# A change to a kernel

A Trainium2 kernel in raw Bass. Each change is traced through the code before it is run; then its result is given, and at the end why.

## The inputs

From the reference program:

~~~python
kernel_name = 'mk_adj_preln_d2_adj_r2_45198a'
_drawn_inputs = setup_inputs
def setup_inputs(seed: int=0):
    np.random.seed(seed)
    _w = jnp.asarray
    def _rec_inputs():
        import jax
        import jax.numpy as jnp
        _gk = jax.random.key(seed)
        x = -0.000929 + 1 * jax.random.normal(jax.random.fold_in(_gk, 1), (4096, 128), jnp.float32)
        _a = jax.random.bernoulli(jax.random.fold_in(_gk, 2), 0.000488281, (4096, 4096))
        _a = jnp.logical_or(_a, jnp.swapaxes(_a, -1, -2))
        _a = jnp.logical_or(_a, jnp.eye(4096, dtype=bool))
        adj = _a.astype(jnp.int32)
        return (x, adj)
    x, adj = _rec_inputs()
    def _L0_gnn_setup():
        import jax, jax.numpy as jnp
        import numpy as np
        from jax import lax
        N = 4096
        D = 128
        CHUNK = 128
        key = jax.random.key(seed)
        k1, k2 = jax.random.split(key)
        x = jax.random.normal(k1, (N, D), dtype=jnp.float32)
        adj = jax.random.randint(k2, (N, N), 0, 2, dtype=jnp.int32)
        return {'x': x, 'adj': adj}
    _L0_gnn_all = _L0_gnn_setup()
    _L0_gnn_in = {k: v for k, v in _L0_gnn_all.items() if k in ()}
    del _L0_gnn_all
    def _L1_gnn_setup():
        import jax, jax.numpy as jnp
        import numpy as np
        N = 6144
        IN_DIM = 128
        OUT_DIM = 128
        LR_SLOPE = 0.01
        NEG_INF = -9e+16
        key = jax.random.key(seed)
        k1, k2, k3, k4 = jax.random.split(key, 4)
        emb_mat = jax.random.normal(k1, (N, IN_DIM), dtype=jnp.float32)
        adj_mat = jax.random.randint(k2, (N, N), 0, 2, dtype=jnp.int32)
        W = jax.random.normal(k3, (OUT_DIM, IN_DIM), dtype=jnp.float32) * (2.0 / (IN_DIM + OUT_DIM)) ** 0.5
        a = jax.random.normal(k4, (2 * OUT_DIM, 1), dtype=jnp.float32) * (2.0 / (2 * OUT_DIM + 1)) ** 0.5
        return {'emb_mat': emb_mat, 'adj_mat': adj_mat, 'W': W, 'a': a}
    _L1_gnn_all = _L1_gnn_setup()
    _L1_gnn_in = {k: v for k, v in _L1_gnn_all.items() if k in ('W', 'a')}
    del _L1_gnn_all
    return {'x': x, 'adj': adj, 'L1_gnn_W': _L1_gnn_in['W'], 'L1_gnn_a': _L1_gnn_in['a']}
def setup_inputs(seed=0):
    import zlib
    import numpy as np
    out = dict(_drawn_inputs(seed))
    spreads = {}
    factors = {}
    for name, (base, spread) in spreads.items():
        noise = np.random.default_rng([zlib.crc32(name.encode()), seed]).standard_normal(out[name].shape)
        drawn = base * np.exp(spread * noise) if base else spread * noise
        out[name] = jnp.asarray(drawn.astype(out[name].dtype))
    for name, factor in factors.items():
        out[name] = (out[name] * factor).astype(out[name].dtype)
    return out
~~~

## The kernel

This version passes the check below. Parts that the changes do not touch are left out, as marked.

~~~python
import concourse.bass as bass
from concourse import mybir
from contextlib import ExitStack
import itertools
F32, I32 = mybir.dt.float32, mybir.dt.int32
BF16, F16 = mybir.dt.bfloat16, mybir.dt.float16
ALU = mybir.AluOpType
ACT = mybir.ActivationFunctionType
AX = mybir.AxisListType.X
P = 128
N = 4096
T = N // P
D = 128
HALF = N // 2
GROUPS = 256
BITS = N // GROUPS
LEVELS = 3
SLOTS = 16
BLOCKS = 5
EDGES = BLOCKS * P
SHARE = BLOCKS - 1
MOST = 4
GBLOCKS = SHARE * MOST + 1
E2 = EDGES + 2
ROWLEN = D + 2
EW = D + 1
NEG_SLOPE = 0.01
EPS = 1e-5
HMAX = 64.0
BIG = 1e30
MASKED = -9e16
PAIRS = T // 2
OFF = 0.375
BASE = OFF * OFF
GROUPED = (1, 1, 2, 2, 2, 2, 2, 2, 1, 1)
GROUP_PAIRS = [list(range(sum(GROUPED[:g]), sum(GROUPED[:g + 1]))) for g in range(len(GROUPED))]
GROUP_OF = [g for g, n in enumerate(GROUPED) for _ in range(n)]
BACK = {2: [0], 3: [1], 15: [12], 16: [13], 17: [14], 18: [15], **{p + 3: [p] for p in range(2, 12)}}
EARLY = 2
SQ = 2
LAST = 22
C_ID, C_TRI, C_ROW1, C_IOTA, C_G = 0, P, 2 * P, 3 * P, 3 * P + EDGES
C_PB = C_G + GROUPS
C_S = C_PB + BLOCKS * MOST
C_P1 = C_S + SLOTS
C_SHIFT = C_P1 + 1
C_TRI2 = C_SHIFT + P
C_E0 = C_TRI2 + P
C_DW = C_E0 + 1
C_DC = C_DW + P
DIAGW = GROUPS + T - 1
C_BASE = C_DC + DIAGW
CONSTS = C_BASE + MOST
# ... lines 54 to 75 left out
    def __init__(self, eng, sem):
        self.eng, self.sem, self.n, self.seen = eng, sem, 0, 0
        eng.sem_inc(sem)
        eng.sem_clear(sem)
    def did(self, ins):
        ins.then_inc(self.sem, 1)
        self.n += 1
        return self.n
    def need(self, n):
        if self.seen < n:
            self.eng.wait_ge(self.sem, n)
            self.seen = n
    def then(self, ins):
        self.need(self.did(ins))
    def wait(self):
        self.need(self.n)
def build(nc, x, adj, W, a, consts, out, h_rows, e_rows):
    ctx = ExitStack()
    with ctx:
        def sb(name, shape, dt=F32):
            return ctx.enter_context(nc.sbuf_tensor(name, shape, dt))
        def ps(name, cols):
            return ctx.enter_context(nc.psum_tensor(name, [P, cols], F32))
        def sem(name):
            return ctx.enter_context(nc.semaphore(name))
# ... lines 101 to 110 left out
        diag_c = sb("diag_c", [P, DIAGW], BF16)
        shift_w = sb("shift_w", [P, 2, P], F16)
        first_row = cst[:, C_E0:C_E0 + 1]
        tri = sb("tri", [P, P], F16)
        iota_e = sb("iota_e", [P, EDGES], F16)
        cut_w = sb("cut_w", [P, 2, P], F16)
        adj_in = sb("adj_in", [P, 2, N], I32)
        mask = sb("mask", [P, 2, 2, N], BF16)
        X = sb("X", [P, T, D])
        H = sb("H", [P, T, D])
        EN = sb("EN", [P, T, D + 2])
        G = sb("G", [P, 2, GBLOCKS, EW])
# ... lines 123 to 139 left out
        red_all = sb("red_all", [P, T, BLOCKS])
        idx = sb("idx", [P, len(GROUPED), MOST * BLOCKS], I32)
        top = sb("top", [P, MOST, SLOTS])
        keys2 = sb("keys2", [P, 2, GROUPS])
        topi = sb("topi", [P, MOST, SLOTS], I32)
        grp = sb("grp", [P, MOST, SLOTS], I32)
        powr = sb("powr", [P, LEVELS, MOST * SLOTS], I32)
        rem = sb("rem", [P, LEVELS, MOST * SLOTS])
        shf = sb("shf", [P, LEVELS, MOST * SLOTS], I32)
        cand = sb("cand", [P, MOST, LEVELS, SLOTS])
        cand2 = sb("cand2", [P, MOST, LEVELS * SLOTS])
        val = sb("val", [P, MOST, SLOTS])
        valid = sb("valid", [P, MOST, SLOTS])
        V = sb("V", [P, T, 20], F16)
        NV = sb("NV", [P, MOST, 20], F16)
        ge_s = sb("ge_s", [P, MOST, E2], F16)
        kpos = sb("kpos", [P, MOST * BLOCKS])
        onehot = sb("onehot", [P, MOST * BLOCKS, SLOTS])
        pick = sb("pick", [P, MOST * BLOCKS, SLOTS])
        lastm = sb("lastm", [P, MOST * BLOCKS])
        cut = sb("cut", [P, 2 * MOST, EDGES], BF16)
        scan = sb("scan", [P, EDGES])
        scanT = sb("scanT", [P, 2, BLOCKS, P])
        S = sb("S", [P, 2, 2, BLOCKS, P])
        agg = sb("agg", [P, 2, D])
        h1p = sb("h1p", [P, 2, D])
        h1Tp = sb("h1Tp", [P, 2, P])
        h1, h1T = h1p[:, 0, :], h1Tp[:, 0, :]
        WX = sb("WX", [P, D + 2])
        Wsb = sb("Wsb", [P, D])
        asb = sb("asb", [P, 2])
        work = adj_in[:, :, :].rearrange("p q n -> p (q n)").bitcast(F32)
        G_last = work[:, 0:(2 * SHARE + 1) * EW].rearrange("p (b d) -> p b d", d=EW)
        work = work[:, 0:12 * EDGES].rearrange("p (k q e) -> p k q e", k=6, q=2)
        z, exp_pos, exp_neg, prob = (work[:, k] for k in range(4))
        probT = work[:, 4].rearrange("p q (b d) -> p q b d", b=BLOCKS)
# ... lines 176 to 188 left out
        O = sb("O", [P, 2, D])
# ... lines 190 to 193 left out
        ones = sb("ones", [P, P])
        ones_h = sb("ones_h", [P, P], F16)
        row_in = adj_in
        hT = EN[:, :, :].rearrange("p t d -> p (t d)")[:, 0:N]
        wide = mask[:, 0, :, :].rearrange("p u n -> p (u n)").bitcast(F32)
        e_wide = adj_in[:, 1, :].bitcast(F32)
        t_all = H[:, :, :].rearrange("p t d -> p (t d)")
        by_tile = lambda buf, t: buf.rearrange("p (r t) -> p t r", t=T)[:, bass.ds(t, 1), :].rearrange("p a r -> p (a r)")
        aggT = h1T
        front_ps = ps("front_ps", 1024)
        key_ps = front_ps[:, 0:512]
        emb_ps = front_ps[:, 512:1024]
        list_ps = ps("list_ps", 512)
        gt_ps = ps("gt_ps", 1024)
        back_ps = ps("back_ps", 1024)
        seg_ps = ps("seg_ps", 512)
        LB = list_ps[:, 8:8 + 20 * BLOCKS * MOST].rearrange("p (b v) -> p b v", v=20)
        above_ps = list_ps[:, 8 + 20 * BLOCKS * MOST:8 + 20 * (BLOCKS + 1) * MOST].rearrange("p (u v) -> p u v", v=20)
        tb_ps = [back_ps, front_ps]
        seg2 = seg_ps[:, 0:2 * D].rearrange("p (u d) -> p u d", u=2)
        cst_in, x_in, w_in = sem("cst_in"), [sem(f"x_in{c}") for c in range(4)], sem("w_in")
        cst_made = sem("cst_made")
        adj_loaded = [[sem(f"adj_loaded{q}{h}") for h in range(2)] for q in range(2)]
        signed = sem("signed")
        diag_in = sem("diag_in")
        keys_made, keys_taken = sem("keys_made"), sem("keys_taken")
        counted, start_made, spans_made = sem("counted"), sem("start_made"), sem("spans_made")
        lists_made, lists_taken = sem("lists_made"), sem("lists_taken")
        idx_ready = sem("idx_ready")
        cut_made, cut_saved = sem("cut_made"), sem("cut_saved")
        gathered = [[sem(f"gathered{q}_{b}") for b in range(GBLOCKS)] for q in range(2)]
        gt_made, scanned = sem("gt_made"), sem("scanned")
        back_made, back_saved = sem("back_made"), sem("back_saved")
        ends_made, seg_made, seg_taken = sem("ends_made"), sem("seg_made"), sem("seg_taken")
        x1_stats, std1_made, rstd1_made, h1_made, h1T_made, h1T_saved = (sem("x1_stats"), sem("std1_made"), sem("rstd1_made"), sem("h1_made"), sem("h1T_made"), sem("h1T_saved"))
# ... lines 229 to 241 left out
        def settled(eng, who):
            eng.sem_inc(passed[who])
# ... lines 244 to 260 left out
        def wait(eng, s, value):
            if isinstance(value, int) and value <= 0:
                return
            eng.wait_ge(s, value)
        def span(g):
            return GROUP_PAIRS[g][0] * 2, len(GROUP_PAIRS[g]) * 2
        def closes(s):
            return next((g for g, pairs in enumerate(GROUP_PAIRS) if pairs[-1] == s), None)
        def back(s):
            return BACK.get(s, [])
        def place(t):
            g = GROUP_OF[t // 2]
            return g, t - span(g)[0]
        def rows(g, half):
            return G_last if half == 0 and g == len(GROUPED) - 1 else G[:, g % 2, :, :]
        def landed(g, b, half):
            use = lambda k, n: sum(1 for f in range(k) if f % 2 == g % 2 and b <= SHARE * span(f)[1])
            return 16 * (use(g + 1, 0) + (use(len(GROUPED), 0) if half else 0))
        def pair(buf, i, cols=slice(None)):
            return buf[:, bass.ds(i * 2, 2), cols] if len(buf.shape) == 3 else buf[:, bass.ds(i * 2, 2)]
        XC = 4
        TC = T // XC
        def flag(eng):
            eng.wait_ge(flag_made, 1)
            return eng.value_load(general[0:1, 0:1], min_val=0, max_val=1 << 20)
        def tile(buf, t, cols=slice(None)):
            return buf[:, bass.ds(t, 1), cols].rearrange("p a d -> p (a d)")
# ... lines 288 to 296 left out
            def load_half(i, u, h):
                t = i * 2 + u
                wait(sp, signed, (t - 2) * 2 + h + 1)
                sp.dma_start(adj_in[:, u, h * HALF:(h + 1) * HALF],
                             tile(adj_v, t, slice(h * HALF, (h + 1) * HALF))).then_inc(adj_loaded[u][h], 16)
            def load(i):
                for u in range(2):
                    for h in range(2):
                        load_half(i, u, h)
# ... lines 306 to 313 left out
            def step(s):
                if s + 2 < PAIRS:
                    load(s + 2)
                if s == PAIRS - 2:
                    with nc.allow_non_contiguous_dma(reason="diagonal"):
                        sp.dma_start(diag[:, :], diag_v).then_inc(diag_in, 16)
                for e in back(s - 3):
                    sp.wait_ge(emb_saved, e + 1)
                    sp.dma_start(pair(e_v, e), pair(EN, e)).then_inc(emb_stored[e % 2], 16)
# ... lines 323 to 343 left out
        def _(pool):
            pool.wait_ge(h0_stored, 16 * XC)
            def gather(table, width, half, g, blocks):
                for b in blocks:
                    k = (b // SHARE) * BLOCKS + b % SHARE if b < SHARE * span(g)[1] else span(g)[1] * BLOCKS - 1
                    pool.indirect_dma_start(out=rows(g, half)[:, b, 0:width], out_offset=None, in_=table,
                                            in_offset=bass.IndirectOffsetOnAxis(ap=idx[:, g, k:k + 1], axis=0)).then_inc(gathered[g % 2][b], 16)
            def fetch(table, width, half, g, freed):
                t0, n = span(g)
                for u in range(n):
                    if g >= 2:
                        old, m = span(g - 2)
                        pool.wait_ge(freed, old + min(u + (u == n - 1), m - 1) + 1)
                    settled(pool, "pool")
                    gather(table, width, half, g, range(SHARE * u, SHARE * (u + 1) + (u == n - 1)))
            for g in range(len(GROUPED)):
                pool.wait_ge(idx_ready, g + 1)
                if g == len(GROUPED) - 1:
                    pool.wait_ge(signed, 2 * T)
                fetch(h_rows, D, 0, g, gt_made)
            for q in range(2):
                pool.wait_ge(emb_stored[q], 16 * PAIRS // 2)
            for g in range(len(GROUPED)):
                fetch(e_rows, EW, 1, g, num_made)
        @block.scalar
        def _(act):
            def square(i, u, h):
                t = i * 2 + u
                act.wait_ge(adj_loaded[u][h], i * 16 + 16)
                wait(act, keys_made, t - 3)
                act.activation(mask[:, i % 2, u, h * HALF:(h + 1) * HALF], adj_in[:, u, h * HALF:(h + 1) * HALF], ACT.Square,
                               bias=minus_off[:, :], accum_out=tile(deg, t, slice(h, h + 1))).then_inc(signed, 1)
            def inverse(c):
                ts = slice(c * TC, (c + 1) * TC)
                act.wait_ge(stats0, c + 1)
                act.activation(std[:, ts], mv[:, ts, 1], ACT.Sqrt, bias=eps[:, :]).then_inc(std0_made, 1)
# ... lines 380 to 390 left out
            act.wait_ge(wx_ps_made, 1)
            act.activation(WX[:, :], emb_ps[:, 0:D + 2], ACT.Copy).then_inc(wx_saved, 1)
            for i in range(1, SQ):
                for u in range(2):
                    for h in range(2):
                        square(i, u, h)
            def save_scan(p, u):
                act.wait_ge(back_made, p * 2 + u + 1)
                wait(act, seg_made, p * 2 + u - 1)
                act.activation(scanT[:, u, :, :].rearrange("p b d -> p (b d)"), back_ps[:, 0:EDGES], ACT.Copy).then_inc(back_saved, 1)
            def save_cut(t):
                act.wait_ge(cut_made, t + 1)
                wait(act, scanned, t - 2 * MOST + 1)
                act.activation(cut[:, t % (2 * MOST), :], back_ps[:, 0:EDGES], ACT.Copy).then_inc(cut_saved, 1)
            def normalise(r):
                act.wait_ge(x1_stats, r + 1)
                act.activation(pair(std, r), mv1[:, :, 1], ACT.Sqrt, bias=eps[:, :]).then_inc(std1_made, 1)
                wait(act, h1T_made, r)
                for u in range(2):
                    ins = act.activation(h1p[:, u, :], tile(X, r * 2 + u), ACT.Relu, bias=nmr[:, bass.ds(r * 2 + u, 1)])
                ins.then_inc(h1_made, 1)
            def save_turned(e):
                act.wait_ge(h1T_made, e + 1)
                act.activation(h1Tp[:, :, :].rearrange("p u d -> p (u d)"), emb_ps[:, 0:2 * P], ACT.Copy).then_inc(h1T_saved, 1)
            def save_emb(e):
                act.wait_ge(emb_made, e + 1)
                act.wait_ge(rstd1_made, e + 1)
                for u in range(2):
                    ins = act.activation(tile(EN, e * 2 + u), emb_ps[:, u * (D + 2):(u + 1) * (D + 2)], ACT.Copy,
                                         scale=rstd[:, bass.ds(e * 2 + u, 1)])
                ins.then_inc(emb_saved, 1)
            def step(s):
                def squares(halves, when):
                    if when and s + SQ < PAIRS:
                        for u, h in halves:
                            square(s + SQ, u, h)
                late = s < EARLY
                ps, rs, es = back(s), back(s - 1), back(s - 2)
                cuts = range(*(lambda t0, n: (t0, t0 + n))(*span(closes(s)))) if closes(s) is not None else ()
                squares(((0, 0), (0, 1)), not late)
                if ps:
                    save_scan(ps[0], 0)
                if es:
                    save_turned(es[0])
                squares(((1, 0),), not late)
                if ps:
                    save_scan(ps[0], 1)
                squares(((1, 1),), not late)
                for p in ps[1:]:
                    save_scan(p, 0)
                    save_scan(p, 1)
                if rs:
                    normalise(rs[0])
                squares(((0, 0), (0, 1)), late)
                for t in cuts[:1]:
                    save_cut(t)
                if es:
                    save_emb(es[0])
                for t in cuts[1:]:
                    save_cut(t)
                squares(((1, 0), (1, 1)), late)
                for e in es[1:]:
                    save_turned(e)
                    save_emb(e)
                for r in rs[1:]:
                    normalise(r)
            for s in range(LAST):
                step(s)
            def mark_outside(t, u):
                if isinstance(t, int) and t >= T:
                    return
                wait(act, z_made, t - 1)
                act.activation(outside[:, u, :], iota_e[:, :], ACT.Square, bias=mid[:, bass.ds(t, 1)]).then_inc(c_out, 1)
                act.wait_ge(c_out, t + 1)
                act.activation(outside[:, u, :], outside[:, u, :], ACT.Relu, bias=reach[:, bass.ds(t, 1)], scale=BIG).then_inc(outside_made, 1)
            def tile1(t, u):
                if not isinstance(t, int) or t >= 1:
                    act.wait_ge(probT_made, t)
                    wait(act, num_made, t - 2)
                    act.activation(probT[:, 1 - u, :, :].rearrange("p b d -> p (b d)"), gt_ps[:, 0:EDGES], ACT.Copy).then_inc(probT_saved, 1)
                if not isinstance(t, int) or t < T:
                    act.wait_ge(m_made, t + 1)
                    wait(act, probs_made, t - 1)
# ... lines 474 to 484 left out
            with act.If(flag(act) > 0):
                with act.Fori(0, T) as t:
# ... lines 487 to 489 left out
                    act.wait_ge(gh1T_ps, t + 1)
                    act.activation(h1T, emb_ps[:, 0:P], ACT.Copy).then_inc(gh1T_saved, 1)
                with act.Fori(0, T) as t:
                    act.wait_ge(gmax1_made, t + 1)
                    act.activation(e_wide, e_wide, ACT.Exp, bias=neg_max[:, 0:1], accum_out=den[:, 0:1]).then_inc(gprob_made, 1)
        @block.vector
        def _(dve):
            def means(link, t):
                at = t % 4
                done = [link.did(dve.bn_stats(stat6[:, at + u, :], X[:, t + u, :])) for u in range(2)]
                for u in range(2):
                    link.need(done[u])
                    link.did(dve.bn_aggr(mv[:, t + u, :], stat6[:, at + u, :]))
            def scales(c):
                ts = slice(c * TC, (c + 1) * TC)
                dve.wait_ge(std0_made, c + 1)
                link.then(dve.reciprocal(rstd[:, ts], std[:, ts]))
                link.did(dve.scalar_tensor_tensor(nmr[:, ts], mv[:, ts, 0], -1.0, rstd[:, ts], ALU.mult, ALU.mult))
                link.wait()
                dve.sem_inc(scales0)
            def relu_norm(c):
                for t in range(c * TC, (c + 1) * TC):
                    link.did(dve.tensor_scalar(H[:, t, :], X[:, t, :], rstd[:, t:t + 1], nmr[:, t:t + 1], ALU.mult, ALU.add))
                link.wait()
                piece = H[:, c * TC:(c + 1) * TC, :].rearrange("p t d -> p (t d)")
                dve.tensor_scalar(piece, piece, 0.0, None, ALU.max).then_inc(h0_made2, 1)
            dve.memset(minus_off[:, :], -OFF)
            dve.memset(eps[:, :], EPS)
# ... lines 518 to 528 left out
                dve.tensor_scalar(code_w[:, k, :], ident, float(2 ** (k + 10)), None, ALU.mult)
            dve.tensor_copy(key_row[:, :], cst[:, C_G:C_G + GROUPS])
            dve.tensor_copy(diag_w[:, :], cst[:, C_DW:C_DW + P])
            dve.tensor_copy(diag_c[:, :], cst[:, C_DC:C_DC + DIAGW])
            dve.memset(ones_b[:, :], 1.0).then_inc(cst_made, 1)
            dve.wait_ge(cst_made, 1)
            scales(XC - 1)
            def scan_max(p, u):
                t = p * 2 + u
                dve.wait_ge(gt_made, t + 1)
                dve.wait_ge(cut_saved, t + 1)
                wait(dve, back_made, t)
                dve.tensor_tensor_scan(scan[:, :], cut[:, t % (2 * MOST), :], gt_ps[:, 0:EDGES], 0.0, ALU.add, ALU.max).then_inc(scanned, 1)
            def row_ends(p, u, part):
                lo, hi = ((0, 3), (3, BLOCKS))[part]
                last = last_row[:, bass.ds(p * 2 + u, 1), lo:hi].rearrange("p a b -> p b a").broadcast_to([P, hi - lo, P])
                dve.wait_ge(lists_taken, GROUP_OF[p] + 1)
                wait(dve, seg_made, (p - 1) * 2)
                dve.tensor_tensor(S[:, p % 2, u, lo:hi, :], row1.rearrange("p (a r) -> p a r", a=1).broadcast_to([P, hi - lo, P]),
                                  last, ALU.is_equal).then_inc(ends_made, 1)
            def inverse_std(i):
                dve.wait_ge(std1_made, i + 1)
                dve.reciprocal(pair(rstd, i), pair(std, i)).then_inc(rstd1_made, 1)
            def residual(r):
                dve.wait_ge(seg_made, r * 2 + 2)
                dve.tensor_tensor(agg[:, :, :], seg2, pair(H, r), ALU.max).then_inc(seg_taken, 1)
                yield
                wait(dve, std1_made, r)
# ... lines 557 to 571 left out
            def read_keys(s):
                ps, es = back(s), back(s - 2)
                more = itertools.chain(*(residual(r) for r in back(s - 1)))
                go = lambda: next(more, None)
                g = closes(s)
                if s < PAIRS:
                    at = (s - GROUP_PAIRS[GROUP_OF[s]][0]) * 2
                    dve.wait_ge(keys_made, s * 2 + 2)
                    link = Chain(dve, c_keys)
                    keys = [key_ps[:, u * GROUPS:(u + 1) * GROUPS] for u in range(2)]
                    m = [link.did(dve.max(top[:, at + u, 0:8], keys[u])) for u in range(2)]
                    for u in range(2):
                        link.need(m[u])
                        m[u] = link.did(dve.match_replace(keys2[:, u, :], top[:, at + u, 0:8], keys[u], -1.0))
                    link.need(m[0])
                    link.did(dve.max(top[:, at, 8:16], keys2[:, 0, :]))
                    link.need(m[1])
                    dve.sem_inc(keys_taken)
                    m = link.did(dve.max(top[:, at + 1, 8:16], keys2[:, 1, :]))
                if ps:
                    scan_max(ps[0], 0)
                if g is not None:
                    t0, n = span(g)
                    w = n * SLOTS
# ... lines 596 to 611 left out
                    link.need(m)
                    link.did(dve.tensor_reduce(rest[:, take], rem[:, LEVELS - 1, 0:w].rearrange("p (u s) -> p u s", u=n), AX, ALU.max))
                    link.need(k)
                    m = []
# ... lines 616 to 620 left out
                    for u in range(n):
                        link.need(m[u])
                        m[u] = link.did(dve.max(val[:, u, 0:8], cands[u]))
                    go()
                    for u in range(n):
# ... lines 626 to 628 left out
                    for u in range(n):
                        link.need(m[u])
                        m[u] = link.did(dve.max(val[:, u, 8:16], cand2[:, u, :]))
                    go()
                    link.wait()
# ... lines 634 to 642 left out
                    pass
                for e in es:
                    inverse_std(e)
                if ps:
                    scan_max(ps[0], 1)
                for p in ps[1:]:
                    for u in range(2):
                        scan_max(p, u)
            def spans(g):
                t0, n = span(g)
                take = slice(t0, t0 + n)
                dve.wait_ge(start_made, g + 1)
                wait(dve, cut_made, t0)
                link = Chain(dve, c_span)
                a = link.did(dve.tensor_tensor_scan(begin[:, 1:n], list_ps[:, 4:4 + n - 1], base[:, 1:n], 0.0, ALU.add, ALU.max))
                link.did(dve.tensor_copy(NV[:, 0:n, 0:19], above_ps[:, 0:n, 0:19]))
                link.need(a)
                a = link.did(dve.tensor_tensor(carry[:, 0:n], begin[:, 0:n], base[:, 0:n], ALU.subtract))
                link.need(a)
                b = link.did(dve.tensor_tensor(start[:, take], list_ps[:, 0:n], carry[:, 0:n], ALU.add))
                link.did(dve.scalar_tensor_tensor(V[:, take, 16], carry[:, 0:n], first_row, list_ps[:, 0:n], ALU.mult, ALU.add))
                link.need(b)
                for u in range(n):
                    ins = dve.tensor_scalar(ge_s[:, u, 2:E2], iota_e[:, :], start[:, t0 + u:t0 + u + 1], None, ALU.is_ge)
                    if u < n - 1:
                        link.did(ins)
                link.wait()
                ins.then_inc(spans_made, 1)
            def lists(s):
                g = closes(s)
                ends = iter([(p, u, part) for p in back(s + 1)[:1] for u in range(2) for part in range(2)])
                def fill():
                    for p, u, part in itertools.islice(ends, 1):
                        row_ends(p, u, part)
                fill()
                if g is not None:
                    t0, n = span(g)
                    dve.wait_ge(lists_made, g + 1)
                    link = Chain(dve, c_list)
                    at = slice(0, n * BLOCKS)
                    over_slots = lambda v: v.rearrange("p (b s) -> p b s", s=1).broadcast_to([P, n * BLOCKS, SLOTS])
                    flat = lambda buf: buf[:, t0:t0 + n, :].rearrange("p a b -> p (a b)")
                    link.did(dve.tensor_tensor(kpos[:, at], edge_pb[:, at], LB[:, at, 16], ALU.subtract))
                    fill()
                    link.wait()
                    link.did(dve.tensor_tensor(onehot[:, at, :], slot_iota.rearrange("p (b s) -> p b s", b=1).broadcast_to([P, n * BLOCKS, SLOTS]),
                                               over_slots(kpos[:, at]), ALU.is_equal))
                    link.did(dve.scalar_tensor_tensor(lastm[:, at], kpos[:, at], 1.0, LB[:, at, 18], ALU.add, ALU.is_equal))
                    fill()
                    link.wait()
                    link.did(dve.tensor_tensor(pick[:, at, :], onehot[:, at, :], LB[:, at, 0:SLOTS], ALU.mult))
                    link.did(dve.tensor_tensor(flat(last_row), lastm[:, at], LB[:, at, 17], ALU.mult))
                    link.wait()
                    dve.sem_inc(lists_taken)
                    link.did(dve.tensor_reduce(flat(red_all), pick[:, at, :], AX, ALU.add))
                    fill()
                    link.wait()
                    shared = red_all[:, t0 + 1:t0 + n, 0]
                    link.did(dve.tensor_tensor(shared, shared, red_all[:, t0:t0 + n - 1, SHARE], ALU.add))
                    link.wait()
                    dve.tensor_scalar(idx[:, g, at], flat(red_all), float(N // 2), float(N - 1), ALU.add, ALU.min).then_inc(idx_ready, 1)
                for p, u, part in ends:
                    row_ends(p, u, part)
            relu_norm(2)
            relu_norm(3)
            dve.memset(ge_s[:, :, 0:2], 0.0)
            dve.memset(ones[:, :], 1.0)
            dve.memset(ones_h[:, :], 1.0)
            dve.memset(cut_w[:, 0, :], -HMAX)
            dve.memset(cut_w[:, 1, :], HMAX)
            dve.tensor_copy(tri[:, :], cst[:, C_TRI:C_TRI + P])
            dve.tensor_copy(iota_e[:, :], cst[:, C_IOTA:C_IOTA + EDGES])
            dve.memset(begin[:, :], 0.0)
            dve.memset(V[:, :, 16:20], 0.0).then_inc(cst_made, 1)
# ... lines 717 to 720 left out
            def step(s):
                for p in back(s)[1:]:
                    for u in range(2):
                        for part in range(2):
                            row_ends(p, u, part)
                read_keys(s)
                if closes(s) is not None:
                    spans(closes(s))
                lists(s)
            for s in range(LAST):
# ... lines 731 to 755 left out
            link.then(dve.tensor_tensor(junk[:, 0:T], tgt, src, ALU.add))
            dve.scalar_tensor_tensor(xself[:, :], junk[:, 0:T], NEG_SLOPE, junk[:, 0:T], ALU.mult, ALU.max).then_inc(self_made, 1)
            def tile1(t, u):
                has = not isinstance(t, int)
# ... lines 760 to 805 left out
            dve.wait_ge(bad_summed, 1)
            dve.tensor_copy(general[:, :], list_ps[:, 0:1]).then_inc(flag_made, 1)
            for t in range(T + 2):
                tile1(t, t % 2)
            with dve.If(flag(dve) > 0):
# ... lines 811 to 846 left out
                with dve.Fori(0, T) as t:
# ... lines 848 to 869 left out
                    link.then(dve.reciprocal(dn[:, 1:2], den[:, 0:1]))
                    link.then(dve.tensor_scalar(num[:, 1, :], seg_ps[:, 0:D], dn[:, 1:2], 0.0, ALU.mult, ALU.max))
                    dve.wait_ge(gout_stored, t * 16 + 16)
                    link.then(dve.tensor_tensor(O[:, 0, :], num[:, 1, :], tile(X, t), ALU.add))
                    dve.sem_inc(gout_made)
        @block.tensor
        def _(pe):
            pe.wait_ge(cst_made, 1)
            pe.wait_ge(w_in, 48)
            pe.transpose(emb_ps[:, 0:D], Wsb[:, :], ident)
            pe.matmul(emb_ps[:, D:D + 1], Wsb[:, :], asb[:, 1:2], start=True, stop=True)
            pe.matmul(emb_ps[:, D + 1:D + 2], Wsb[:, :], asb[:, 0:1], start=True, stop=True).then_inc(wx_ps_made, 1)
            def codes(i, u):
                pe.wait_ge(signed, i * 4 + u * 2 + 2)
                if u == 0:
                    wait(pe, keys_taken, i)
                keys = key_ps[:, u * GROUPS:(u + 1) * GROUPS]
                pe.matmul(keys, ones_b[:, :], key_row[:, :], start=True, stop=False)
                for k in range(BITS):
                    pe.matmul(keys, code_w[:, k, :], mask[:, i % 2, u, k * GROUPS:(k + 1) * GROUPS], start=False, stop=False)
                first = T - 1 - (i * 2 + u)
                pe.matmul(keys, diag_w[:, :], diag_c[:, first:first + GROUPS], start=False, stop=True).then_inc(keys_made, 1)
            codes(0, 0)
            codes(0, 1)
            def turn_gathered(p, u):
                t = p * 2 + u
                g, v = place(t)
                wait(pe, scanned, t)
                for b in range(BLOCKS):
                    pe.wait_ge(gathered[g % 2][v * SHARE + b], landed(g, v * SHARE + b, 0))
                    ins = pe.transpose(gt_ps[:, b * P:(b + 1) * P], rows(g, 0)[:, v * SHARE + b, 0:D], ident)
                ins.then_inc(gt_made, 1)
            def turn_back(i, u):
                pe.wait_ge(scanned, i * 2 + u + 1)
                for b in range(BLOCKS):
                    ins = pe.transpose(back_ps[:, b * P:(b + 1) * P], scan[:, b * P:(b + 1) * P], ident)
                ins.then_inc(back_made, 1)
            def pick_ends(p, u):
                pe.wait_ge(back_saved, p * 2 + u + 1)
                pe.wait_ge(ends_made, p * 4 + u * 2 + 2)
                if u == 0:
                    wait(pe, seg_taken, p)
                for b in range(BLOCKS):
                    ins = pe.matmul(seg_ps[:, u * D:(u + 1) * D], S[:, p % 2, u, b, :], scanT[:, u, b, :], start=(b == 0), stop=(b == BLOCKS - 1))
                ins.then_inc(seg_made, 1)
            def cuts(g):
                t0, n = span(g)
                for u in range(n):
                    wait(pe, cut_saved, t0 + u)
                    if u == 0:
                        wait(pe, back_saved, 2 * sum(len(back(s)) for s in range(GROUP_PAIRS[g][-1] + 1)))
                    for lo, hi in ((0, 512), (512, EDGES)):
                        pe.matmul(back_ps[:, lo:hi], cut_w[:, 0, :], ge_s[:, u, lo + 2:hi + 2], start=True, stop=False)
                        ins = pe.matmul(back_ps[:, lo:hi], cut_w[:, 1, :], ge_s[:, u, lo + 1:hi + 1], start=False, stop=True)
                    ins.then_inc(cut_made, 1)
            def turn_h1(e):
                pe.wait_ge(h1_made, e + 1)
                if e == 0:
                    pe.wait_ge(wx_saved, 1)
                wait(pe, emb_saved, e)
                for u in range(2):
                    ins = pe.transpose(emb_ps[:, u * P:(u + 1) * P], h1p[:, u, :], ident)
                ins.then_inc(h1T_made, 1)
            def embed(e):
                pe.wait_ge(h1T_saved, e + 1)
                for u in range(2):
                    ins = pe.matmul(emb_ps[:, u * (D + 2):(u + 1) * (D + 2)], h1Tp[:, u, :], WX[:, :], start=True, stop=True)
                ins.then_inc(emb_made, 1)
            def starts(g):
                t0, n = span(g)
                pe.wait_ge(counted, g + 1)
                wait(pe, lists_taken, g)
                cnt_h = V[:, t0:t0 + n, 18]
                pe.matmul(list_ps[:, 0:n], tri[:, :], cnt_h, start=True, stop=True)
                pe.matmul(list_ps[:, 4:4 + n], ones_h[:, :], cnt_h, start=True, stop=True)
                pe.matmul(above_ps[:, 0:n, :], shift_w[:, 0, :], V[:, t0:t0 + n, :], start=True, stop=True)
                pe.matmul(above_ps[:, 0:n, 16], shift_w[:, 1, :], cnt_h, start=True, stop=True).then_inc(start_made, 1)
            def fill_lists(g):
                t0, n = span(g)
                pe.wait_ge(spans_made, g + 1)
                for u in range(n):
                    for b in range(BLOCKS):
                        at = 8 + 20 * (u * BLOCKS + b)
                        edges = slice(2 + b * P, 2 + (b + 1) * P)
                        pe.matmul(list_ps[:, at:at + 19], ge_s[:, u, edges], V[:, t0 + u, 0:19], start=True, stop=False)
                        ins = pe.matmul(list_ps[:, at:at + 19], ge_s[:, u, edges], NV[:, u, 0:19], start=False, stop=True)
                ins.then_inc(lists_made, 1)
            def step(s):
                ps, es, g = back(s), back(s - 2), closes(s)
                more = s + 1 < PAIRS
                if ps:
                    turn_gathered(ps[0], 0)
                if more and s >= EARLY:
                    codes(s + 1, 0)
                if ps:
                    pe.wait_ge(cut_saved, min(T, sum(span(f)[1] for f in range(len(GROUPED)) if GROUP_PAIRS[f][-1] < s)))
                    turn_back(ps[0], 0)
                if es:
                    turn_h1(es[0])
                if ps:
                    turn_gathered(ps[0], 1)
                if more and s >= EARLY:
                    codes(s + 1, 1)
                if es:
                    embed(es[0])
                if g is not None:
                    starts(g)
                if ps:
                    pick_ends(ps[0], 0)
                    turn_back(ps[0], 1)
                if g is not None:
                    fill_lists(g)
                if ps:
                    pick_ends(ps[0], 1)
                for p in ps[1:]:
                    for u in range(2):
                        turn_gathered(p, u)
                        turn_back(p, u)
                        pick_ends(p, u)
                if more and s < EARLY:
                    codes(s + 1, 0)
                    codes(s + 1, 1)
                if g is not None:
                    cuts(g)
                for e in es[1:]:
                    turn_h1(e)
                    embed(e)
            for s in range(LAST):
                step(s)
            pe.wait_ge(checked, 1)
            pe.matmul(list_ps[:, 0:1], ones[:, :], bad_row[:, :], start=True, stop=True).then_inc(bad_summed, 1)
            def targets(t):
                g, v = place(t)
                wait(pe, z_made, t - 1)
                for b in range(BLOCKS):
                    pe.wait_ge(gathered[g % 2][v * SHARE + b], landed(g, v * SHARE + b, 1))
                    ins = pe.matmul(tb_ps[t % 2][:, b * P:(b + 1) * P], rows(g, 1)[:, v * SHARE + b, D:D + 1].broadcast_to([P, P]), ident, start=True, stop=True)
                ins.then_inc(tb_made, 1)
            def turn_prob(t, u):
                pe.wait_ge(probs_made, t + 1)
                wait(pe, probT_saved, t)
                for b in range(BLOCKS):
                    ins = pe.transpose(gt_ps[:, b * P:(b + 1) * P], prob[:, u, b * P:(b + 1) * P], ident)
                ins.then_inc(probT_made, 1)
            def product(t):
                g, v = place(t)
                pe.wait_ge(probT_saved, t + 1)
                wait(pe, num_taken, t)
                for b in range(BLOCKS):
                    ins = pe.matmul(seg_ps[:, 0:D], probT[:, t % 2, b, :], rows(g, 1)[:, v * SHARE + b, 0:D], start=(b == 0), stop=(b == BLOCKS - 1))
                ins.then_inc(num_made, 1)
# ... lines 1021 to 1030 left out
            with pe.If(flag(pe) > 0):
# ... lines 1032 to 1037 left out
                with pe.Fori(0, T) as t:
                    pe.wait_ge(gh1_made, t + 1)
                    pe.transpose(emb_ps[:, 0:P], h1, ident).then_inc(gh1T_ps, 1)
                    pe.wait_ge(gh1T_saved, t + 1)
                    pe.matmul(emb_ps[:, P:P + D + 2], h1T, WX[:, :], start=True, stop=True).then_inc(gemb_ps, 1)
                    pe.wait_ge(gt_ready, t + 1)
                    pe.matmul(seg_ps[:, 0:P], zmax[:, 0:1].broadcast_to([P, P]), ident, start=True, stop=True).then_inc(gt_ps_made, 1)
                with pe.Fori(0, T) as t:
                    def product(j, first, last):
                        pe.wait_ge(gprob_ready, t * T + j + 1)
                        pe.transpose(emb_ps[:, 0:P], h1, ident).then_inc(gprobT_ps, 1)
                        pe.wait_ge(gprobT_saved, t * T + j + 1)
                        ins = pe.matmul(seg_ps[:, 0:D], h1T, tile(EN, j, slice(0, D)), start=first, stop=last)
                        if last:
                            ins.then_inc(gnum_made, 1)
# ... lines 1053 to 1056 left out
def kernel(**inputs):
# ... lines 1058 to 1065 left out
    for name, value in given.items():
        a = _np.ascontiguousarray(value)
        arrays[f"in_{name}_dram"] = a
        args.append(nc.dram_tensor(f"in_{name}_dram", a.shape, _mybir.dt.from_np(a.dtype), kind="ExternalInput").ap())
    args.append(nc.dram_tensor("out_0_dram", (N, D), _mybir.dt.float32, kind="ExternalOutput").ap())
    args.append(nc.dram_tensor("h_rows", (N, D), _mybir.dt.float32, kind="Internal").ap())
    args.append(nc.dram_tensor("e_rows", (N, ROWLEN), _mybir.dt.float32, kind="Internal").ap())
# ... lines 1073 to 1076 left out
~~~

## The check

Each version is built for the chip and then run in the instruction-level simulator with its race detector on. The run must end, and the outputs must be finite and agree with the reference within bounds. A version can fail by a data race, a semaphore race, a deadlock, NaN or inf, wrong values, a read of memory that it has not written, or a refusal by the build. The simulator fills memory that was never written with NaN and refuses most reads of bytes that still belong to an earlier tile.

## Change 1, to the kernel above

~~~diff
--- before.py
+++ after.py
@@ -152,12 +152,12 @@
         valid = sb("valid", [P, MOST, SLOTS])
         V = sb("V", [P, T, 20], F16)
         NV = sb("NV", [P, MOST, 20], F16)
-        ge_s = sb("ge_s", [P, MOST, E2], F16)
+        ge_s = sb("ge_s", [P, 2 * MOST, E2], F16)
         kpos = sb("kpos", [P, MOST * BLOCKS])
         onehot = sb("onehot", [P, MOST * BLOCKS, SLOTS])
         pick = sb("pick", [P, MOST * BLOCKS, SLOTS])
         lastm = sb("lastm", [P, MOST * BLOCKS])
-        cut = sb("cut", [P, 2 * MOST, EDGES], BF16)
+        cut = sb("cut", [P, 4, EDGES], BF16)
         scan = sb("scan", [P, EDGES])
         scanT = sb("scanT", [P, 2, BLOCKS, P])
         S = sb("S", [P, 2, 2, BLOCKS, P])
@@ -400,8 +400,8 @@
                 act.activation(scanT[:, u, :, :].rearrange("p b d -> p (b d)"), back_ps[:, 0:EDGES], ACT.Copy).then_inc(back_saved, 1)
             def save_cut(t):
                 act.wait_ge(cut_made, t + 1)
-                wait(act, scanned, t - 2 * MOST + 1)
-                act.activation(cut[:, t % (2 * MOST), :], back_ps[:, 0:EDGES], ACT.Copy).then_inc(cut_saved, 1)
+                wait(act, scanned, t - 3)
+                act.activation(cut[:, t % 4, :], back_ps[:, 0:EDGES], ACT.Copy).then_inc(cut_saved, 1)
             def normalise(r):
                 act.wait_ge(x1_stats, r + 1)
                 act.activation(pair(std, r), mv1[:, :, 1], ACT.Sqrt, bias=eps[:, :]).then_inc(std1_made, 1)
@@ -426,8 +426,11 @@
                             square(s + SQ, u, h)
                 late = s < EARLY
                 ps, rs, es = back(s), back(s - 1), back(s - 2)
-                cuts = range(*(lambda t0, n: (t0, t0 + n))(*span(closes(s)))) if closes(s) is not None else ()
-                squares(((0, 0), (0, 1)), not late)
+                nexts = back(s + 1)
+                squares(((0, 0),), not late)
+                for p in nexts:
+                    save_cut(p * 2)
+                squares(((0, 1),), not late)
                 if ps:
                     save_scan(ps[0], 0)
                 if es:
@@ -442,12 +445,10 @@
                 if rs:
                     normalise(rs[0])
                 squares(((0, 0), (0, 1)), late)
-                for t in cuts[:1]:
-                    save_cut(t)
                 if es:
                     save_emb(es[0])
-                for t in cuts[1:]:
-                    save_cut(t)
+                for p in nexts:
+                    save_cut(p * 2 + 1)
                 squares(((1, 0), (1, 1)), late)
                 for e in es[1:]:
                     save_turned(e)
@@ -538,7 +539,7 @@
                 dve.wait_ge(gt_made, t + 1)
                 dve.wait_ge(cut_saved, t + 1)
                 wait(dve, back_made, t)
-                dve.tensor_tensor_scan(scan[:, :], cut[:, t % (2 * MOST), :], gt_ps[:, 0:EDGES], 0.0, ALU.add, ALU.max).then_inc(scanned, 1)
+                dve.tensor_tensor_scan(scan[:, :], cut[:, t % 4, :], gt_ps[:, 0:EDGES], 0.0, ALU.add, ALU.max).then_inc(scanned, 1)
             def row_ends(p, u, part):
                 lo, hi = ((0, 3), (3, BLOCKS))[part]
                 last = last_row[:, bass.ds(p * 2 + u, 1), lo:hi].rearrange("p a b -> p b a").broadcast_to([P, hi - lo, P])
@@ -652,7 +653,7 @@
                 t0, n = span(g)
                 take = slice(t0, t0 + n)
                 dve.wait_ge(start_made, g + 1)
-                wait(dve, cut_made, t0)
+                wait(dve, cut_made, t0 + n - 2 * MOST)
                 link = Chain(dve, c_span)
                 a = link.did(dve.tensor_tensor_scan(begin[:, 1:n], list_ps[:, 4:4 + n - 1], base[:, 1:n], 0.0, ALU.add, ALU.max))
                 link.did(dve.tensor_copy(NV[:, 0:n, 0:19], above_ps[:, 0:n, 0:19]))
@@ -663,7 +664,7 @@
                 link.did(dve.scalar_tensor_tensor(V[:, take, 16], carry[:, 0:n], first_row, list_ps[:, 0:n], ALU.mult, ALU.add))
                 link.need(b)
                 for u in range(n):
-                    ins = dve.tensor_scalar(ge_s[:, u, 2:E2], iota_e[:, :], start[:, t0 + u:t0 + u + 1], None, ALU.is_ge)
+                    ins = dve.tensor_scalar(ge_s[:, (t0 + u) % (2 * MOST), 2:E2], iota_e[:, :], start[:, t0 + u:t0 + u + 1], None, ALU.is_ge)
                     if u < n - 1:
                         link.did(ins)
                 link.wait()
@@ -674,6 +675,7 @@
                 def fill():
                     for p, u, part in itertools.islice(ends, 1):
                         row_ends(p, u, part)
+                fill()
                 fill()
                 if g is not None:
                     t0, n = span(g)
@@ -912,16 +914,14 @@
                 for b in range(BLOCKS):
                     ins = pe.matmul(seg_ps[:, u * D:(u + 1) * D], S[:, p % 2, u, b, :], scanT[:, u, b, :], start=(b == 0), stop=(b == BLOCKS - 1))
                 ins.then_inc(seg_made, 1)
-            def cuts(g):
-                t0, n = span(g)
-                for u in range(n):
-                    wait(pe, cut_saved, t0 + u)
-                    if u == 0:
-                        wait(pe, back_saved, 2 * sum(len(back(s)) for s in range(GROUP_PAIRS[g][-1] + 1)))
-                    for lo, hi in ((0, 512), (512, EDGES)):
-                        pe.matmul(back_ps[:, lo:hi], cut_w[:, 0, :], ge_s[:, u, lo + 2:hi + 2], start=True, stop=False)
-                        ins = pe.matmul(back_ps[:, lo:hi], cut_w[:, 1, :], ge_s[:, u, lo + 1:hi + 1], start=False, stop=True)
-                    ins.then_inc(cut_made, 1)
+            def cuts(p, u):
+                t = p * 2 + u
+                pe.wait_ge(spans_made, GROUP_OF[p] + 1)
+                wait(pe, cut_saved, t)
+                for lo, hi in ((0, 512), (512, EDGES)):
+                    pe.matmul(back_ps[:, lo:hi], cut_w[:, 0, :], ge_s[:, t % (2 * MOST), lo + 2:hi + 2], start=True, stop=False)
+                    ins = pe.matmul(back_ps[:, lo:hi], cut_w[:, 1, :], ge_s[:, t % (2 * MOST), lo + 1:hi + 1], start=False, stop=True)
+                ins.then_inc(cut_made, 1)
             def turn_h1(e):
                 pe.wait_ge(h1_made, e + 1)
                 if e == 0:
@@ -951,18 +951,20 @@
                     for b in range(BLOCKS):
                         at = 8 + 20 * (u * BLOCKS + b)
                         edges = slice(2 + b * P, 2 + (b + 1) * P)
-                        pe.matmul(list_ps[:, at:at + 19], ge_s[:, u, edges], V[:, t0 + u, 0:19], start=True, stop=False)
-                        ins = pe.matmul(list_ps[:, at:at + 19], ge_s[:, u, edges], NV[:, u, 0:19], start=False, stop=True)
+                        pe.matmul(list_ps[:, at:at + 19], ge_s[:, (t0 + u) % (2 * MOST), edges], V[:, t0 + u, 0:19], start=True, stop=False)
+                        ins = pe.matmul(list_ps[:, at:at + 19], ge_s[:, (t0 + u) % (2 * MOST), edges], NV[:, u, 0:19], start=False, stop=True)
                 ins.then_inc(lists_made, 1)
             def step(s):
                 ps, es, g = back(s), back(s - 2), closes(s)
                 more = s + 1 < PAIRS
+                for p in back(s + 1):
+                    cuts(p, 0)
                 if ps:
                     turn_gathered(ps[0], 0)
                 if more and s >= EARLY:
                     codes(s + 1, 0)
                 if ps:
-                    pe.wait_ge(cut_saved, min(T, sum(span(f)[1] for f in range(len(GROUPED)) if GROUP_PAIRS[f][-1] < s)))
+                    pe.wait_ge(cut_saved, min(2 * (ps[0] + 1) + len(back(s + 1)), T))
                     turn_back(ps[0], 0)
                 if es:
                     turn_h1(es[0])
@@ -981,6 +983,8 @@
                     fill_lists(g)
                 if ps:
                     pick_ends(ps[0], 1)
+                for p in back(s + 1):
+                    cuts(p, 1)
                 for p in ps[1:]:
                     for u in range(2):
                         turn_gathered(p, u)
@@ -989,8 +993,6 @@
                 if more and s < EARLY:
                     codes(s + 1, 0)
                     codes(s + 1, 1)
-                if g is not None:
-                    cuts(g)
                 for e in es[1:]:
                     turn_h1(e)
                     embed(e)
~~~

### Trace

1. Hunks, in order.
   - `ge_s` grows from 4 to 8 slots of E2 = 642 F16. `cut` shrinks from 8 to 4 slots of 640 BF16.
   - `save_cut` uses slot t % 4 and waits `scanned` t-3.
   - ACT `step` saves the cuts of back(s+1), the u = 0 one early and the u = 1 one after `save_emb`.
   - `scan_max` reads slot t % 4.
   - `spans` waits `cut_made` t0+n-8 and writes ge_s slot (t0+u) % 8.
   - `lists` gets one more `fill()`.
   - PE `cuts(p, u)` makes one tile, waiting `spans_made` and `cut_saved`. Its `back_saved` wait is gone.
   - `fill_lists` reads the new ge_s slots.
   - PE `step` calls cuts(p, 0) first and cuts(p, 1) after `pick_ends(ps[0], 1)`. The wait before `turn_back` changes, and the old `cuts(g)` call is removed.

2. Space. ge_s goes from 4*642*2 = 5136 to 10272 B per partition, and cut from 8*640*2 = 10240 to 5120. The net is +16 B, so a sum is unnecessary.

3. Which cuts are made, and when? BACK gives 2:0, 3:1, none at 4, 5:2, 6:3, up to 18:15, one pair each. So PE makes p=0 at s=1, p=1 at s=2, nothing at s=3, p=2 at s=4, p=3 at s=5, on to p=15 at s=17. Tiles 0..31 come once each in increasing order, so `cut_made` = t+1 after tile t. ACT walks the same list through `nexts = back(s + 1)`, and LAST = 22 covers s=17.

4. Are the spans ready? Groups close at s = 0, 1, 3, 5, 7, 9, 11, 13, 14, 15.
   - p=0 (g0) is cut at 1, p=1 (g1) at 2, p=2 (g2) at 4, p=4 (g3) at 6.
   - p=12 (g7) is cut at 14, p=14 (g8) at 16, p=15 (g9) at 17.
   - Each comes after the closing step, in which PE's `fill_lists` already waited `spans_made` g+1. The explicit wait in `cuts` is therefore met when PE arrives.

5. ge_s ring. Could `spans(g)` overwrite a slot still to be read?
   - The last tile written is t0+n-1, whose slot held t0+n-9. That tile's cut matmuls have completed when `cut_made` ≥ t0+n-8, exactly the wait; lower tiles are covered too.
   - The other reader is `fill_lists` of an older group. DVE waited `lists_made` in `lists` for that group before reaching this `spans`. This also protects NV, which stays single.
   - Columns 0:2 come from `memset(ge_s[:, :, 0:2])`, which covers all 8 slots.
   - At g=3 (tiles 8..11) slots 0..3 are rewritten and the wait is 4. At g=9 (tiles 30, 31) the wait is 24.

6. Can that wait deadlock? g=3 at s=5 needs 4, and PE has made 4 by s=2. g=4 at s=7 needs 8, made by s=5. g=5 at 9 needs 12, made by s=7. g=7 at 13 needs 20, made by s=11. g=8 at 14 needs 22, made by s=12. g=9 at 15 needs 24, made by s=13. All lie in earlier PE steps.

7. cut ring. `save_cut(t)` overwrites tile t-4. `scanned` ≥ t-3 means the scan of t-4 is complete. For t=4 it waits 1, and for t=31 it waits 28. `scan_max` waits `cut_saved` t+1 and reads the same t % 4. In the usual step s the scanned pair is q=p-1: save_cut(2p) needs `scanned` 2q-1 and save_cut(2p+1) needs 2q, both from DVE's previous steps. No cycle arises.

8. back_ps is shared by cuts and turned scans. PE order in step s is cuts(p,0), turn_back(q,0), turn_back(q,1), cuts(p,1). ACT order is save_cut(2p), save_scan(q,0), save_scan(q,1), save_cut(2p+1), which matches. Each overwrite in turn:
   - turn_back(q,0) after cuts(p,0): the wait is 2(q+1)+len(back(s+1)). s=2 gives 3, with tiles 0, 1, 2 made. s=3 gives 4 of 4. s=5 gives 7, with tiles 0..6 made. s=17 gives 31. s=18 gives 32. It is always the exact number made so far.
   - turn_back(q,1): `pick_ends(ps[0], 0)` stands before it and waits `back_saved` 2q+1.
   - cuts(p,1): the removed `back_saved` wait is replaced by `pick_ends(ps[0], 1)`, which waits `back_saved` 2q+2. In steps 1 and 4, where ps is empty, `cut_saved` ≥ 2p+1 protects the preceding cuts(p,0).
   - cuts(p,0) at the next step: `cut_saved` ≥ 2p covers the preceding cuts(p-1,1). At s=4 the preceding writer is turn_back(1,1) of step 3, whose save was waited for by pick_ends(1,1).
   - The later `targets` uses back_ps after pick_ends(15,1). So that region stays ordered.

9. Does ACT's early save_cut block anything PE needs first? In step s ACT does square(s+2,0,0), needing `keys_made` 2s+1, met from PE step s-1. It then waits for cuts(p,0), PE's first work of step s. PE finishing step s-1 needs scanned tiles, row ends and embed inputs:
   - Scans of step s-1 use cuts saved in ACT step s-2.
   - codes(s) needs squares of i=s, done in ACT step s-2 or before the loop.
   - embed in s-1 needs `save_turned`, which is in ACT step s-1.

   None is behind the new save.

10. Second save in step s. ACT waits for cuts(p,1), which follows `fill_lists(g)` and pick_ends(q,1). Those need DVE's spans and scans of step s. DVE's `inverse_std` needs normalise from ACT step s-1. DVE's scan_max(q,1) needs gt_made, and PE gets there after turn_back(q,0), which needs save_cut(2p), already issued earlier in ACT step s. `save_emb` precedes the second save and needs embed, which PE issues before cuts(p,1). The chain runs forward.

11. Early steps. At s=1 PE runs cuts(0,0), starts(1), fill_lists(1), cuts(0,1), codes(2). codes(2,1) needs `signed` 12, from ACT step 0's late squares. ACT step 1 does save_cut(0), squares of i=3 needing `keys_made` 3, then save_cut(1), then squares needing 4. PE has made keys 0..3 by the end of its step 0, so this finishes.

12. The extra `fill()`. row_ends(p,0,1) merely moves forward. Its waits equal those of the first call: `lists_taken` GROUP_OF+1 (group closed earlier) and `seg_made` 2(p-1), PE step s-1. islice on an exhausted iterator yields nothing, and `ends_made` order is unchanged.

13. Values. cuts reads the ge_s slot of tile t in columns lo+2 and lo+1, as before. The start=True/False pairs keep their 512-column and 128-column banks. fill_lists pairs the same slot with V[t0+u] and NV[u].

14. Parts of the constants, read_keys, residual, tile1 and kernel are left out. A view of cut or ge_s there cannot be judged.

15. The riskiest access is cuts(p,1) overwriting back_ps without its own `back_saved` wait, and `pe.wait_ge(back_saved, p * 2 + u + 1)` in the preceding pick_ends closes it. No fault is found in the printed lines; the forecast is that the version should pass.

Verdict before the run: it passes the check (chance of passing: 90 in 100).

### Result

The version passed the check. It also gave the right result on a Trainium2 chip.

## Why change 1 passed

A near version failed with a data race:

~~~text
PsumBankConflict: PSUM bank conflict (core 0): Activation READ(turn_ps) and the earlier PE WRITE(turn_ps) both use PSUM bank 4, partitions 0-31, and nothing orders them: the earlier instruction is PE instruction #204 and engine Activation is only synchronized with PE instructions through #171.
Prior Instruction I-5615 :  PE Matmult wait:S[gathered0_8]>=16 out=[dt.float32@turn_ps_set+512:[[2048, 128], [1, 128]]] in=[dt.float32@cst_set:[[1993, 128], [1, 128]], dt.float32@G_set+1032:[[4386, 128], [1, 128]]] start_tensor_calc=True stop_tensor_calc=True is_transpose=True tile_size=(128, 128) tile_position=(0, 0)  update:S[gt_made]++1
[cut]
~~~

From that version to this one (the hunks that bear on the fault; 3 others are left out):

~~~diff
--- before.py
+++ after.py
@@ -205,6 +205,6 @@
         emb_ps = front_ps[:, 512:1024]
         list_ps = ps("list_ps", 512)
-        turn_ps = ps("turn_ps", 2048)
-        gt_ps, cut_ps, back_ps = (turn_ps[:, k * EDGES:(k + 1) * EDGES] for k in range(3))
+        gt_ps = ps("gt_ps", 1024)
+        back_ps = ps("back_ps", 1024)
         seg_ps = ps("seg_ps", 512)
         LB = list_ps[:, 8:8 + 20 * BLOCKS * MOST].rearrange("p (b v) -> p b v", v=20)
@@ -402,5 +402,5 @@
                 act.wait_ge(cut_made, t + 1)
                 wait(act, scanned, t - 3)
-                act.activation(cut[:, t % 4, :], cut_ps, ACT.Copy).then_inc(cut_saved, 1)
+                act.activation(cut[:, t % 4, :], back_ps[:, 0:EDGES], ACT.Copy).then_inc(cut_saved, 1)
             def normalise(r):
                 act.wait_ge(x1_stats, r + 1)
@@ -918,7 +919,7 @@
                 pe.wait_ge(spans_made, GROUP_OF[p] + 1)
                 wait(pe, cut_saved, t)
-                for lo, hi in ((0, 384), (384, EDGES)):
-                    pe.matmul(cut_ps[:, lo:hi], cut_w[:, 0, :], ge_s[:, t % (2 * MOST), lo + 2:hi + 2], start=True, stop=False)
-                    ins = pe.matmul(cut_ps[:, lo:hi], cut_w[:, 1, :], ge_s[:, t % (2 * MOST), lo + 1:hi + 1], start=False, stop=True)
+                for lo, hi in ((0, 512), (512, EDGES)):
+                    pe.matmul(back_ps[:, lo:hi], cut_w[:, 0, :], ge_s[:, t % (2 * MOST), lo + 2:hi + 2], start=True, stop=False)
+                    ins = pe.matmul(back_ps[:, lo:hi], cut_w[:, 1, :], ge_s[:, t % (2 * MOST), lo + 1:hi + 1], start=False, stop=True)
                 ins.then_inc(cut_made, 1)
             def turn_h1(e):
@@ -964,4 +965,5 @@
                     codes(s + 1, 0)
                 if ps:
+                    pe.wait_ge(cut_saved, min(2 * (ps[0] + 1) + len(back(s + 1)), T))
                     turn_back(ps[0], 0)
                 if es:
@@ -984,4 +984,6 @@
                 if ps:
                     pick_ends(ps[0], 1)
+                for p in back(s + 1):
+                    cuts(p, 1)
                 for p in ps[1:]:
                     for u in range(2):
~~~

The easiest place to break is `back_ps`, which the cuts and turned-back scans now use in alternation. PE may write it again only after ACT has copied it out. Before `turn_back(ps[0], 0)` the line `pe.wait_ge(cut_saved, min(2 * (ps[0] + 1) + len(back(s + 1)), T))` asks for every cut made so far: 3 at s=2, 31 at s=17. `cuts(p, 1)` stands after `pick_ends(ps[0], 1)`, which waits `back_saved` 2q+2, where q is the pair in `ps`.

The near version shows the other condition, separate banks. Its `turn_ps` was sliced by 640 columns. Thus the last `gt_ps` block, columns 512 to 639, shared a 512-column bank with the start of `cut_ps` at column 640. The message names the PE transpose at `turn_ps_set+512` with `gt_made`. `gathered0_8` at 16 fits tile 1. The Activation read is likely `save_cut` of tile 2 or 3; the message does not print it. Nothing ordered the two, although their columns differ.

Here `gt_ps = ps("gt_ps", 1024)` and `back_ps = ps("back_ps", 1024)` give each buffer two whole banks, so ACT's cut copy never meets a gathered transpose. The PSUM page states the rule per bank and quadrant, not per address, and the message applies it.

The trace in hindsight. The forecast was right. Step 8 decided it, with step 5 for the `ge_s` ring and step 7 for `cut`. The recount gives waits of 3, 4, 7, 31 and 32 before `turn_back(q, 0)`, 4 and 24 for the `spans` of groups 3 and 9, and `scanned` 1 and 28 for the cut ring. The trace never compared the bank of `gt_ps` with that of `back_ps`, the point on which the near version failed; the separate allocations close it. Step 14 left the omitted lines unjudged, and the pass settles that doubt for those that the simulator executed; the chip run gave the right result as well.

To carry over. When PE work for one PSUM buffer is moved between work for another, list the banks of both and check that no bank holds one buffer's columns while another engine reads the other's with nothing that orders the two. Where one buffer serves two producers in turn, count the save semaphore before every overwrite.
